# First full version of the adapter-selected MoE feed-forward with residual: hand-synchronised five-engine kernel with low-rank expert products, top-2 routing and a two-block output pass

A Trainium2 kernel in raw Bass, reviewed for correctness before it was run.

## The reference

~~~python
import numpy as np
import jax
import jax.numpy as jnp
def _softmax(x, axis=-1):
    return jax.nn.softmax(x, axis=axis)
def _gelu(x):
    return jax.nn.gelu(x, approximate=True)
def _silu(x):
    return jax.nn.silu(x)
def _sigmoid(x):
    return jax.nn.sigmoid(x)
def _layernorm(x, axis=-1, eps=1e-05):
    m = jnp.mean(x, axis=axis, keepdims=True)
    v = jnp.var(x, axis=axis, keepdims=True)
    return (x - m) / jnp.sqrt(v + eps)
def _scatter_add(tgt, idx, src, axis=0):
    return tgt.at[idx].add(src)
def _segment_sum(src, seg, n):
    return jax.ops.segment_sum(src, seg, n)
kernel_name = 'mk_adaln_ffn_d1_seqx_r4_321f85'
def setup_inputs(seed: int=0):
    np.random.seed(seed)
    _w = jnp.asarray
    def _rec_inputs():
        import jax
        import jax.numpy as jnp
        _rk = jax.random.key(seed)
        x = -0.000125 + 0.9999 * jax.random.normal(jax.random.fold_in(_rk, 1), (8, 256, 1024), jnp.float32)
        _lenS = 256 - jax.random.randint(jax.random.fold_in(_rk, 7), (8,), 0, max(1, 256 // 4) + 1, jnp.int32)
        _lenS2 = 256 - jax.random.randint(jax.random.fold_in(_rk, 8), (8,), 0, max(1, 256 // 4) + 1, jnp.int32)
        itok_B_3_7 = jax.random.randint(jax.random.fold_in(_rk, 11), (8,), 3, 8, jnp.int32)
        return (x, itok_B_3_7)
    x, itok_B_3_7 = _rec_inputs()
    def _L0_cond_setup():
        import jax, jax.numpy as jnp
        import numpy as np
        RANK = 16
        ALPHA = 16.0
        SCALING = ALPHA / RANK
        N_ADAPTERS = 8
        IN_F = 1024
        OUT_F = 1024
        BATCH = 4
        SEQ = 512
        key = jax.random.key(seed)
        kx, ka, kb, ki = jax.random.split(key, 4)
        x = jax.random.normal(kx, (BATCH, SEQ, IN_F), dtype=jnp.float32)
        A = jax.random.normal(ka, (N_ADAPTERS, OUT_F, RANK), dtype=jnp.float32) * 0.02
        B = jax.random.normal(kb, (N_ADAPTERS, RANK, IN_F), dtype=jnp.float32) * 0.02
        adapter_ids = jax.random.randint(ki, (BATCH,), 0, N_ADAPTERS, dtype=jnp.int32)
        return {'x': x, 'A': A, 'B': B, 'adapter_ids': adapter_ids}
    _L0_cond_all = _L0_cond_setup()
    _L0_cond_in = {k: v for k, v in _L0_cond_all.items() if k in ('A', 'B')}
    del _L0_cond_all
    def _L0_ffn_setup():
        import jax, jax.numpy as jnp
        import numpy as np
        TOP_K = 2
        key = jax.random.key(seed)
        k1, k2, k3 = jax.random.split(key, 3)
        B, S, H, O, E = (32, 1, 1024, 1024, 8)
        x = jax.random.normal(k1, (B, S, H), dtype=jnp.float32)
        gate_w = jax.random.normal(k2, (H, E), dtype=jnp.float32) * 0.02
        expert_w = jax.random.normal(k3, (E, H, O), dtype=jnp.float32) * 0.02
        return {'x': x, 'gate_w': gate_w, 'expert_w': expert_w}
    _L0_ffn_all = _L0_ffn_setup()
    _L0_ffn_in = {k: v for k, v in _L0_ffn_all.items() if k in ('gate_w', 'expert_w')}
    del _L0_ffn_all
    return {'x': x, 'itok_B_3_7': itok_B_3_7, 'L0_cond_A': _L0_cond_in['A'], 'L0_cond_B': _L0_cond_in['B'], 'L0_ffn_gate_w': _L0_ffn_in['gate_w'], 'L0_ffn_expert_w': _L0_ffn_in['expert_w']}
def reference(x, itok_B_3_7, L0_cond_A, L0_cond_B, L0_ffn_gate_w, L0_ffn_expert_w):
    import jax
    import jax.numpy as jnp
    def _L0_cond_ref(x, A, B, adapter_ids):
        import jax, jax.numpy as jnp
        import numpy as np
        RANK = 16
        ALPHA = 16.0
        SCALING = ALPHA / RANK
        N_ADAPTERS = 8
        IN_F = 1024
        OUT_F = 1024
        BATCH = 4
        SEQ = 512
        B_sel = B[adapter_ids]
        A_sel = A[adapter_ids]
        Bx = jnp.einsum('bni,bri->bnr', x, B_sel)
        out = jnp.einsum('bnr,bor->bno', Bx, A_sel)
        return out * SCALING
    def _L0_ffn_ref(x, gate_w, expert_w):
        import jax, jax.numpy as jnp
        import numpy as np
        TOP_K = 2
        E = expert_w.shape[0]
        gate_logits = jnp.einsum('bsh,he->bse', x, gate_w)
        top_vals, top_idx = jax.lax.top_k(gate_logits, TOP_K)
        probs = jax.nn.softmax(top_vals, axis=-1)
        onehot = jax.nn.one_hot(top_idx, E, dtype=x.dtype)
        w_e = jnp.einsum('bsk,bske->bse', probs, onehot)
        expert_out = jnp.einsum('bsh,eho->bseo', x, expert_w)
        out = jnp.einsum('bseo,bse->bso', expert_out, w_e)
        return out
    x = x + _L0_ffn_ref(_L0_cond_ref(x, L0_cond_A, L0_cond_B, itok_B_3_7), L0_ffn_gate_w, L0_ffn_expert_w)
    return x
_drawn_inputs = setup_inputs
def setup_inputs(seed=0):
    import zlib
    import numpy as np
    out = dict(_drawn_inputs(seed))
    spreads = {}
    factors = {}
    for name, (base, spread) in spreads.items():
        noise = np.random.default_rng([zlib.crc32(name.encode()), seed]).standard_normal(out[name].shape)
        drawn = base * np.exp(spread * noise) if base else spread * noise
        out[name] = jnp.asarray(drawn.astype(out[name].dtype))
    for name, factor in factors.items():
        out[name] = (out[name] * factor).astype(out[name].dtype)
    return out
~~~

## The kernel

A first version; none has passed the check yet.

The kernel never forms the 1024-wide adapter output. It multiplies each batch's adapter A by every expert's weights once, giving rank-16 products that are regrouped into `M_sb`, and folds the gate into B so that one matmul per token tile yields both the rank-16 projection and the eight gate logits. VectorE picks the top two experts, builds their softmax weights and scales the projection per expert. One 128-deep matmul per token tile and 512-column block then gives the update, which is added to a kept copy of x and stored. Expert products, routing and stores run on separate engines with explicit semaphores and double buffers.

~~~python
from contextlib import ExitStack
import concourse.bass as bass
from concourse import mybir
P = 128
F32 = mybir.dt.float32
I32 = mybir.dt.int32
U32 = mybir.dt.uint32
ALU = mybir.AluOpType
ACT = mybir.ActivationFunctionType
TOP = 2
LANES8 = 8
DMA = 16
G_OPS = 15
GAP_OP = 5
def adaln_ffn(nc, x, ids, A, B, gate_w, W, out):
    NB, S, D = x.shape
    NA, H, R = A.shape
    E = W.shape[0]
    O = W.shape[2]
    J = S // P
    C = D // P
    K = H // P
    N = 512
    BLOCKS = O // N
    HALF = K // 2
    STEPS = BLOCKS * E
    PAIRS = E // 2
    RG = R + E
    assert NB * R == P and E * R == P and NB == E and J == 2 and E == LANES8 and BLOCKS == 2
    x_dram = x.rearrange("b (p j) i -> p b j i", j=J)
    out_dram = out.rearrange("b (p j) o -> p b j o", j=J)
    A_dram = A.rearrange("a (p k) r -> a p (k r)", k=K)
    W_dram = W.rearrange("e (p k) o -> p e k o", k=K)
    gate_dram = gate_w.rearrange("(p k) e -> p (k e)", k=K)
    with ExitStack() as ctx:
        def sb(name, shape, dt=F32):
            return ctx.enter_context(nc.sbuf_tensor(name, shape, dt))
        def bank(name, shape):
            return ctx.enter_context(nc.psum_tensor(name, shape, F32))
        def sem(name):
            return ctx.enter_context(nc.semaphore(name))
        ids_sb = sb("ids_sb", [1, NB], I32)
        ident = sb("ident", [P, P])
        seq_mask = sb("seq_mask", [P, NB])
        expert_no = sb("expert_no", [P, E])
        A_sb = sb("A_sb", [P, NB, K * R])
        A_T = sb("A_T", [P, K, NB * R])
        B_sb = sb("B_sb", [P, D])
        gate_sb = sb("gate_sb", [P, K * E])
        AG_diag = sb("AG_diag", [P, NB, E])
        BG_sb = sb("BG_sb", [P, C, NB, RG])
        x_in = [sb(f"x_in{q}", [P, J, D]) for q in range(2)]
        x_keep = sb("x_keep", [P, NB, J, D])
        xT = [sb(f"xT{j}", [P, C, P]) for j in range(J)]
        W_sb = [sb(f"W_sb{n}", [P, HALF, N]) for n in range(4)]
        P_sb = [sb(f"P_sb{q}", [P, N]) for q in range(2)]
        M_sb = sb("M_sb", [P, BLOCKS * NB, N])
        Bx = [sb(f"Bx{q}", [P, J, RG]) for q in range(2)]
        top = sb("top", [P, J, LANES8])
        top_no = sb("top_no", [P, J, LANES8], U32)
        top_nof = sb("top_nof", [P, J, TOP])
        gap = sb("gap", [P, J])
        exp_gap = sb("exp_gap", [P, J])
        total = sb("total", [P, J])
        prob = sb("prob", [P, J, TOP])
        hot = sb("hot", [P, J, TOP, E])
        w_e = sb("w_e", [P, J, E])
        G = [sb(f"G{q}", [P, J, E, R]) for q in range(2)]
        GT = sb("GT", [P, NB, J * P])
        GT_now = [sb(f"GT_now{q}", [P, J, P]) for q in range(2)]
        ps_P = [bank(f"ps_P{q}", [P, N]) for q in range(2)]
        ps_xT = [bank(f"ps_xT{g}", [P, C // 2, P]) for g in range(2)]
        ps_BL = [bank(f"ps_BL{q}", [P, N]) for q in range(2)]
        ps_F = [bank(f"ps_F{j}", [P, N]) for j in range(J)]
        ps_AG = ps_BL[0]
        ps_GT = ps_BL[1]
        ids_landed = sem("ids_landed")
        gate_landed = sem("gate_landed")
        A_landed = sem("A_landed")
        B_landed = sem("B_landed")
        x_landed = [sem(f"x_landed{q}") for q in range(2)]
        W_landed = [sem(f"W_landed{n}") for n in range(4)]
        M_landed = [sem(f"M_landed{q}") for q in range(2)]
        consts_made = sem("consts_made")
        zeroed = sem("zeroed")
        A_turned = sem("A_turned")
        AG_done = sem("AG_done")
        AG_diag_made = sem("AG_diag_made")
        BG_done = sem("BG_done")
        BG_copied = sem("BG_copied")
        xT_done = sem("xT_done")
        xT_copied = sem("xT_copied")
        x_kept = sem("x_kept")
        BL_done = sem("BL_done")
        routed = sem("routed")
        exp_done = sem("exp_done")
        GT_done = sem("GT_done")
        GT_copied = sem("GT_copied")
        W_used = sem("W_used")
        P_copied = sem("P_copied")
        GT_staged = sem("GT_staged")
        F_done = sem("F_done")
        F_added = sem("F_added")
        stored = sem("stored")
        block = ctx.enter_context(nc.Block())
        @block.sync
        def _(sp):
            sp.dma_start(ids_sb[:], ids.rearrange("(a b) -> a b", a=1)).then_inc(ids_landed, DMA)
            sp.wait_ge(ids_landed, DMA)
            for b in range(NB):
                a = sp.value_load(ids_sb[0:1, b:b + 1], min_val=0, max_val=NA - 1)
                sp.dma_start(A_sb[:, b, :], A_dram[bass.ds(a, 1)].rearrange("a p n -> p (a n)")).then_inc(A_landed, DMA)
                sp.dma_start(B_sb[b * R:(b + 1) * R, :],
                             B[bass.ds(a, 1)].rearrange("a r i -> (a r) i")).then_inc(B_landed, DMA)
            with sp.Fori(0, BLOCKS) as blk:
                for e in range(E):
                    sp.wait_ge(P_copied, blk * E + (e + 1))
                    for b in range(NB):
                        sp.dma_start(M_sb[e * R:(e + 1) * R, bass.ds(blk * NB + b, 1), :],
                                     P_sb[e % 2][b * R:(b + 1) * R, :].rearrange("p (a n) -> p a n", a=1)
                                     ).then_inc(M_landed[e % 2], DMA)
        @block.gpsimd
        def _(pool):
            def load_x(b, q):
                pool.dma_start(x_in[q][:], x_dram[:, bass.ds(b, 1)].rearrange("p b j i -> p (b j) i")
                               ).then_inc(x_landed[q], DMA)
            load_x(0, 0)
            load_x(1, 1)
            nc.gpsimd.memset(ident[:], 0.0).then_inc(zeroed, 1)
            nc.gpsimd.memset(seq_mask[:], 1.0).then_inc(zeroed, 1)
            nc.gpsimd.iota(expert_no[:], pattern=[[1, E]], base=0, channel_multiplier=0,
                           allow_small_or_imprecise_dtypes=True).then_inc(consts_made, 1)
            pool.wait_ge(zeroed, 2)
            nc.gpsimd.affine_select(out=ident[:], in_=ident[:], compare_op=ALU.not_equal, fill=1.0, base=0,
                                    pattern=[[-1, P]], channel_multiplier=1).then_inc(consts_made, 1)
            nc.gpsimd.affine_select(out=seq_mask[:], in_=seq_mask[:], compare_op=ALU.is_ge, fill=0.0, base=0,
                                    pattern=[[-R, NB]], channel_multiplier=1).then_inc(zeroed, 1)
            pool.wait_ge(zeroed, 3)
            nc.gpsimd.affine_select(out=seq_mask[:], in_=seq_mask[:], compare_op=ALU.is_ge, fill=0.0, base=R - 1,
                                    pattern=[[R, NB]], channel_multiplier=-1).then_inc(consts_made, 1)
            def keep_x(trip, q, more):
                b = trip * 2 + q
                pool.wait_ge(x_landed[q], trip * DMA + DMA)
                nc.gpsimd.tensor_copy(x_keep[:, bass.ds(b, 1), :, :].rearrange("p b j i -> p (b j) i"),
                                      x_in[q][:]).then_inc(x_kept, 1)
                if more:
                    pool.wait_ge(x_kept, b + 1)
                    pool.wait_ge(xT_done, b * (2 * J) + 2 * J)
                    load_x(b + 2, q)
            with pool.Fori(0, NB // 2 - 1) as trip:
                for q in range(2):
                    keep_x(trip, q, True)
            for q in range(2):
                keep_x(NB // 2 - 1, q, False)
            def stage_and_store(trip, q, first, blk):
                u = trip * 2 + q
                b = u - blk * NB
                if not first:
                    pool.wait_ge(F_done, (u - 2) * J + J)
                pool.wait_ge(GT_copied, NB if blk else b + 1)
                nc.gpsimd.tensor_copy(GT_now[q][:].rearrange("p j t -> p (j t)"),
                                      GT[:, bass.ds(b, 1), :].rearrange("p b t -> p (b t)")).then_inc(GT_staged, 1)
            def store(trip, q, blk):
                u = trip * 2 + q
                b = u - blk * NB
                pool.wait_ge(F_added, u * J + J)
                pool.dma_start(
                    out_dram[:, bass.ds(b, 1), :, blk * N:(blk + 1) * N].rearrange("p b j n -> p (b j) n"),
                    x_keep[:, bass.ds(b, 1), :, blk * N:(blk + 1) * N].rearrange("p b j n -> p (b j) n")
                ).then_inc(stored, DMA)
            for q in range(2):
                stage_and_store(0, q, True, 0)
            with pool.Fori(1, PAIRS) as trip:
                for q in range(2):
                    stage_and_store(trip, q, False, 0)
                    store(trip - 1, q, 0)
            for q in range(2):
                stage_and_store(PAIRS, q, False, 1)
                store(PAIRS - 1, q, 0)
            with pool.Fori(PAIRS + 1, 2 * PAIRS) as trip:
                for q in range(2):
                    stage_and_store(trip, q, False, 1)
                    store(trip - 1, q, 1)
            for q in range(2):
                store(2 * PAIRS - 1, q, 1)
            pool.wait_ge(stored, BLOCKS * NB * DMA)
        @block.scalar
        def _(act):
            def load_W(step, q, half):
                e = step & (E - 1)
                blk = (step >> 3) & 1
                n = 2 * q + half
                act.dma_start(W_sb[n][:],
                              W_dram[:, bass.ds(e, 1), half * HALF:(half + 1) * HALF, bass.ds(blk * N, N)]
                              .rearrange("p e k o -> p (e k) o")).then_inc(W_landed[n], DMA)
            for half in range(2):
                load_W(0, 0, half)
            act.dma_start(gate_sb[:], gate_dram).then_inc(gate_landed, DMA)
            for half in range(2):
                load_W(1, 1, half)
            def copy_BG():
                for pair, ps in enumerate((ps_P[0], ps_P[1], ps_F[0], ps_F[1])):
                    act.wait_ge(BG_done, pair + 1)
                    v = ps[:, 0:2 * (P + NB * E)].rearrange("p (c n) -> p c n", c=2)
                    for c in range(2):
                        nc.scalar.copy(BG_sb[:, 2 * pair + c, :, 0:R],
                                       v[:, c, 0:P].rearrange("p (b r) -> p b r", b=NB)).then_inc(BG_copied, 1)
                        nc.scalar.copy(BG_sb[:, 2 * pair + c, :, R:RG],
                                       v[:, c, P:P + NB * E].rearrange("p (b e) -> p b e", b=NB)).then_inc(BG_copied, 1)
            def load_ahead(trip, q):
                step = trip * 2 + q
                for half in range(2):
                    act.wait_ge(W_used, step * 2 + (half + 1))
                    load_W(step + 2, q, half)
            def copy_P(trip, q, first):
                step = trip * 2 + q
                act.wait_ge(W_used, step * 2 + 2)
                if not first:
                    act.wait_ge(M_landed[q], trip * (NB * DMA))
                nc.scalar.copy(P_sb[q][:], ps_P[q][:]).then_inc(P_copied, 1)
            def copy_GT(b):
                act.wait_ge(GT_done, b + 1)
                nc.scalar.copy(GT[:, bass.ds(b, 1), :].rearrange("p b t -> p (b t)"),
                               ps_GTs(b)).then_inc(GT_copied, 1)
            def exps(b):
                act.wait_ge(routed, b * G_OPS + GAP_OP)
                nc.scalar.activation(exp_gap[:], gap[:], ACT.Exp).then_inc(exp_done, 1)
            def ps_GTs(b):
                return ps_F[1][:, 0:J * P]
            copy_BG()
            for trip in range(1):
                for q in range(2):
                    load_ahead(trip, q)
                    copy_P(trip, q, True)
                    if q:
                        copy_GT(trip * 2 + q - 1)
                    exps(trip * 2 + q)
            with act.Fori(1, PAIRS) as trip:
                for q in range(2):
                    load_ahead(trip, q)
                    copy_P(trip, q, False)
                    copy_GT(trip * 2 + (q - 1))
                    exps(trip * 2 + q)
            for q in range(2):
                load_ahead(PAIRS, q)
                copy_P(PAIRS, q, False)
                if q == 0:
                    copy_GT(NB - 1)
            with act.Fori(PAIRS + 1, 2 * PAIRS - 1) as trip:
                for q in range(2):
                    load_ahead(trip, q)
                    copy_P(trip, q, False)
            for q in range(2):
                copy_P(2 * PAIRS - 1, q, False)
        @block.vector
        def _(dve):
            dve.wait_ge(A_landed, NB * DMA)
            nc.vector.tensor_copy(A_T[:].rearrange("p k (b r) -> p k b r", b=NB),
                                  A_sb[:].rearrange("p b (k r) -> p k b r", k=K)).then_inc(A_turned, 1)
            dve.wait_ge(AG_done, 1)
            dve.wait_ge(consts_made, 3)
            nc.vector.tensor_tensor(AG_diag[:],
                                    ps_AG[:, 0:E].unsqueeze(1).to_broadcast([P, NB, E]),
                                    seq_mask[:].unsqueeze(2).to_broadcast([P, NB, E]), ALU.mult).then_inc(AG_diag_made, 1)
            def copy_xT(b, j):
                for g in range(2):
                    dve.wait_ge(xT_done, b * (2 * J) + (2 * j + g + 1))
                    nc.vector.tensor_copy(xT[j][:, g * (C // 2):(g + 1) * (C // 2), :],
                                          ps_xT[g][:]).then_inc(xT_copied, 1)
            def route(b, q):
                n = [0]
                def link(ins):
                    n[0] += 1
                    ins.then_inc(routed, 1)
                def linked():
                    dve.wait_ge(routed, b * G_OPS + n[0])
                dve.wait_ge(BL_done, b + 1)
                link(nc.vector.tensor_copy(Bx[q][:], ps_BL[q][:, 0:J * RG].rearrange("p (j n) -> p j n", j=J)))
                linked()
                link(nc.vector.memset(total[:], 1.0))
                for j in range(J):
                    link(nc.vector.max(top[:, j, :], Bx[q][:, j, R:RG]))
                linked()
                link(nc.vector.tensor_tensor(gap[:], top[:, :, 1], top[:, :, 0], ALU.subtract))
                for j in range(J):
                    link(nc.vector.max_index(top_no[:, j, :], top[:, j, :], Bx[q][:, j, R:RG]))
                linked()
                link(nc.vector.tensor_copy(top_nof[:], top_no[:, :, 0:TOP]))
                linked()
                link(nc.vector.tensor_tensor(hot[:].rearrange("p j k e -> p (j k) e"),
                                             expert_no[:].unsqueeze(1).to_broadcast([P, J * TOP, E]),
                                             top_nof[:].rearrange("p j k -> p (j k)").unsqueeze(2)
                                             .to_broadcast([P, J * TOP, E]), ALU.is_equal))
                dve.wait_ge(exp_done, b + 1)
                link(nc.vector.tensor_tensor(total[:], total[:], exp_gap[:], ALU.add))
                linked()
                link(nc.vector.reciprocal(prob[:, :, 0], total[:]))
                linked()
                link(nc.vector.tensor_tensor(prob[:, :, 1], prob[:, :, 0], exp_gap[:], ALU.mult))
                linked()
                link(nc.vector.tensor_tensor(hot[:].rearrange("p j k e -> p (j k) e"),
                                             hot[:].rearrange("p j k e -> p (j k) e"),
                                             prob[:].rearrange("p j k -> p (j k)").unsqueeze(2)
                                             .to_broadcast([P, J * TOP, E]), ALU.mult))
                linked()
                link(nc.vector.tensor_tensor(w_e[:], hot[:, :, 0, :], hot[:, :, 1, :], ALU.add))
                linked()
                for j in range(J):
                    last = nc.vector.tensor_tensor(G[q][:, j, :, :],
                                                   Bx[q][:, j, 0:R].unsqueeze(1).to_broadcast([P, E, R]),
                                                   w_e[:, j, :].unsqueeze(2).to_broadcast([P, E, R]), ALU.mult)
                link(last)
                assert n[0] == G_OPS, n[0]
            def x_work(b, q, first):
                copy_xT(b, 0)
                copy_xT(b, 1)
                route(b, q)
            with dve.Fori(0, NB // 2) as trip:
                for q in range(2):
                    x_work(trip * 2 + q, q, False)
            def add(u, blk):
                b = u - blk * NB
                for j in range(J):
                    dve.wait_ge(F_done, u * J + (j + 1))
                    v = x_keep[:, bass.ds(b, 1), j, blk * N:(blk + 1) * N].rearrange("p b n -> p (b n)")
                    nc.vector.tensor_tensor(v, v, ps_F[j][:], ALU.add).then_inc(F_added, 1)
            dve.wait_ge(x_kept, NB)
            for blk in range(BLOCKS):
                with dve.Fori(blk * NB, (blk + 1) * NB) as u:
                    add(u, blk)
        @block.tensor
        def _(pe):
            A_k = [A_T[:, k, :] for k in range(K)]
            pe.wait_ge(A_turned, 1)
            pe.wait_ge(gate_landed, DMA)
            for k in range(K):
                last = nc.tensor.matmul(ps_AG[:, 0:E], A_k[k], gate_sb[:, k * E:(k + 1) * E],
                                        start=(k == 0), stop=(k == K - 1))
            last.then_inc(AG_done, 1)
            def make_BG():
                pe.wait_ge(B_landed, NB * DMA)
                pe.wait_ge(AG_diag_made, 1)
                for pair, ps in enumerate((ps_P[0], ps_P[1], ps_F[0], ps_F[1])):
                    for c in range(2):
                        chunk = B_sb[:, (2 * pair + c) * P:(2 * pair + c + 1) * P]
                        at = c * (P + NB * E)
                        nc.tensor.matmul(ps[:, at:at + P], chunk, ident[:], start=True, stop=True)
                        last = nc.tensor.matmul(ps[:, at + P:at + P + NB * E], chunk,
                                                AG_diag[:].rearrange("p b e -> p (b e)"), start=True, stop=True)
                    last.then_inc(BG_done, 1)
            def experts_product(trip, q, half, first):
                step = trip * 2 + q
                if half == 0 and not first:
                    pe.wait_ge(P_copied, step - 1)
                n = 2 * q + half
                pe.wait_ge(W_landed[n], trip * DMA + DMA)
                for k in range(HALF):
                    kk = half * HALF + k
                    last = nc.tensor.matmul(ps_P[q][:], A_k[kk], W_sb[n][:, k, :],
                                            start=(kk == 0), stop=(kk == K - 1))
                last.then_inc(W_used, 1)
            def x_transposes(b, q, j, first):
                if j == 0:
                    pe.wait_ge(x_landed[q], (b >> 1) * DMA + DMA)
                for g in range(2):
                    if not first:
                        pe.wait_ge(xT_copied, b * (2 * J) + (2 * j + g - 1))
                    for c in range(C // 2):
                        cc = g * (C // 2) + c
                        last = nc.tensor.transpose(ps_xT[g][:, c, :], x_in[q][:, j, cc * P:(cc + 1) * P], ident[:])
                    last.then_inc(xT_done, 1)
            def x_products(b, q, j, first):
                pe.wait_ge(xT_copied, b * (2 * J) + (2 * j + 2))
                if j == 0 and not first:
                    pe.wait_ge(routed, (b - 2) * G_OPS + 1)
                for c in range(C):
                    last = nc.tensor.matmul(ps_BL[q][:, j * RG:(j + 1) * RG], xT[j][:, c, :],
                                            BG_sb[:, c, bass.ds(b, 1), :].rearrange("p b n -> p (b n)"),
                                            start=(c == 0), stop=(c == C - 1))
                if j:
                    last.then_inc(BL_done, 1)
            def g_transposes(b, q, first):
                pe.wait_ge(routed, b * G_OPS + G_OPS)
                if not first:
                    pe.wait_ge(GT_copied, b)
                for j in range(J):
                    last = nc.tensor.transpose(ps_F[1][:, j * P:(j + 1) * P],
                                               G[q][:, j, :, :].rearrange("p e r -> p (e r)"), ident[:])
                last.then_inc(GT_done, 1)
            def x_step(trip, q, first):
                b = trip * 2 + q
                x_transposes(b, q, 0, first and q == 0)
                if first and q == 0:
                    make_BG()
                    pe.wait_ge(BG_copied, 4 * (C // 2))
                experts_product(trip, q, 0, first)
                x_products(b, q, 0, first)
                x_transposes(b, q, 1, False)
                experts_product(trip, q, 1, first)
                x_products(b, q, 1, first)
                if not (first and q == 0):
                    g_transposes(b - 1, 1 - q, first)
            pe.wait_ge(consts_made, 3)
            for q in range(2):
                x_step(0, q, True)
            with pe.Fori(1, PAIRS) as trip:
                for q in range(2):
                    x_step(trip, q, False)
            def final(trip, q, blk, first):
                u = trip * 2 + q
                pe.wait_ge(GT_staged, u + 1)
                for j in range(J):
                    if not first:
                        pe.wait_ge(F_added, u * J + (j + 1 - J))
                    nc.tensor.matmul(ps_F[j][:], GT_now[q][:, j, :],
                                     M_sb[:, bass.ds(u, 1), :].rearrange("p b n -> p (b n)"),
                                     start=True, stop=True).then_inc(F_done, 1)
            def expert_step(trip, q):
                for half in range(2):
                    experts_product(trip, q, half, False)
            expert_step(PAIRS, 0)
            g_transposes(NB - 1, 1, False)
            for q in range(2):
                pe.wait_ge(M_landed[q], PAIRS * NB * DMA)
            pe.wait_ge(GT_copied, NB)
            final(0, 0, 0, True)
            expert_step(PAIRS, 1)
            final(0, 1, 0, False)
            with pe.Fori(1, PAIRS) as trip:
                for q in range(2):
                    expert_step(trip + PAIRS, q)
                    final(trip, q, 0, False)
            for q in range(2):
                pe.wait_ge(M_landed[q], 2 * PAIRS * NB * DMA)
            with pe.Fori(PAIRS, 2 * PAIRS) as trip:
                for q in range(2):
                    final(trip, q, 1, False)
def kernel(x, itok_B_3_7, L0_cond_A, L0_cond_B, L0_ffn_gate_w, L0_ffn_expert_w):
    import numpy as np
    import concourse.bacc as bacc
    from concourse.bass_utils import run_bass_kernel_spmd
    nc = bacc.Bacc("TRN2", target_bir_lowering=False, num_devices=1)
    given = {"x": x, "ids": itok_B_3_7, "A": L0_cond_A, "B": L0_cond_B, "gate_w": L0_ffn_gate_w,
             "W": L0_ffn_expert_w}
    arrays, args = {}, []
    for name, a in given.items():
        a = np.ascontiguousarray(a)
        arrays[f"{name}_dram"] = a
        args.append(nc.dram_tensor(f"{name}_dram", a.shape, mybir.dt.from_np(a.dtype), kind="ExternalInput").ap())
    result = nc.dram_tensor("out_dram", arrays["x_dram"].shape, F32, kind="ExternalOutput").ap()
    adaln_ffn(nc, *args, result)
    r = run_bass_kernel_spmd(nc, [arrays], core_ids=[0])
    return r.results[0]["out_dram"]
~~~

## The check

The check is the build for the chip, then a run in the instruction-level simulator with its race detector on. The run must end, and the outputs must be finite and agree with the reference within bounds. The ways it can end:

A. it passes
B. a data race: two accesses to the same memory (SBUF, PSUM or DRAM) that nothing orders, a PSUM bank conflict among them
C. a semaphore race: a wait that different increments can meet, or an increment or clear that is not ordered with a wait and can change what the wait sees
D. deadlock or hang: instructions wait on each other for ever, whether the build finds the cycle, the simulator stops, or the run times out
E. NaN or inf turns up in an output or on the way
F. wrong values: finite, but they differ from the reference by more than the check allows
G. a read of memory that was never written or still holds another tile's data, or an access out of bounds
H. the build refuses the kernel: no space, an operand or instruction that the hardware rules do not allow, or a check of the builder such as low-precision accumulation
I. the chip stops the program with an error

## The review, before the run

**PSUM banks.** Eight banks are allocated and five are reused for other work.
- `ps_BL[0]` first holds the gate product. `make_BG` waits `AG_diag_made` before any `x_products` write.
- `ps_P` and `ps_F` hold the BG pairs. PE waits `BG_copied` at `4 * (C // 2)` = 16, and `copy_BG` makes 4·2·2 = 16 increments.
- `ps_F[1]` also takes the G transposes. `g_transposes(b)` waits `GT_copied >= b`, and PE waits `GT_copied >= NB` before the first `final`.
- `ps_P[q]` at step s waits `P_copied >= s-1`, which is the copy of step s-2.
- `ps_xT[g]` use number 4b+2j+g waits `xT_copied` one past its previous use.
- `ps_BL[q]` waits `routed >= (b-2)*15+1`, the Bx copy.

The Trainium skill's PSUM page says a starting matmul clears written-bits over the whole bank but leaves the data. The two groups in `ps_BL[q]` run one after the other, and the halves of a `ps_P` group have only other banks' matmuls between them. No partial sum is lost.

**Route chain.** The linked operations are copy, memset, 2 max, subtract, 2 max_index, cast, equality, add, reciprocal, product, scale, sum and the last G, so 15. Subtract is the fifth, matching `GAP_OP`. The skill's VectorE page warns that same-engine read-after-write needs a wait, and every dependent pair has a `linked()` between. `total` is set at op 2 and read at op 10, after the wait for 8. Only the second G write is linked; the first precedes it on the same in-order queue. `exp_gap` is rewritten only after `routed >= b*15+5`, when the previous route has finished.

**Buffers in flight.**
- `x_in[q]` is reloaded after `x_kept >= b+1` and `xT_done >= 4b+4`.
- `xT[j]` is overwritten after transposes that PE issues behind the last `x_products` of b-1.
- `G[q]` of b is written after `BL_done >= b+1`, which PE raises after `g_transposes(b-2)`.
- `W_sb[n]` is reloaded after its own `W_used` count. Load-ahead covers steps 0..13, loading 2..15.
- `P_sb[q]` is rewritten after `M_landed[q] >= trip*128`, eight DMAs of 16 per earlier step of that parity. Step 8 cannot add to `M_landed[0]` before 512 is reached, so PE's wait for 512 is unambiguous; the final 1024 is the total.
- `GT_now[q]` is rewritten after `F_done >= (u-2)*2+2`.
- `x_keep` is added to only after `x_kept >= 8` and stored after `F_added >= 2u+2`. The two blocks use disjoint columns. `stored` ends at 16·16 = 256.

**Deadlock.** ACT runs load-ahead, `copy_P(b)`, `copy_GT(b-1)`, `exps(b)`. `copy_GT(b-1)` needs the end of PE's step b, which needs route b-1, hence `exps(b-1)`, issued one iteration earlier. Route b then gets `exps(b)`. At the changeover, PE does step 8, `g_transposes(7)`, then `final(0)`. ACT's step-9 load-ahead waits on work after `final(0)` that needs only `GT_staged` and `M_landed`. No cycle appears.

**Layout and values.** A, W and gate all split h as `(p k)` with k = 8. B chunks and x transposes use the same contiguous 128 columns. `AG_diag` masks row p to batch p//16, so BG holds B·(A·gate) per batch. Softmax as 1/(1+e^gap) is right, and e^gap is at most 1. `M_sb` rows are (e r), matching the transpose of G. Fp32 reassociation could flip only a nearly exact tie. Every byte read is written first: `M_sb` gets all 128 rows for each of 16 slots.

**Space.** About 192,300 bytes per partition, under the roughly 208 KiB usable.

**Least trusted place.** The builder's treatment of `W_dram[:, bass.ds(e, 1), ..., bass.ds(blk * N, N)]`, with `step & (E - 1)` and `step >> 3` on a loop register, and of merges such as `"p e k o -> p (e k) o"`, whose size-one dimension has an unrelated stride. The code alone does not close this. The many register-based PE operands add some allocation pressure.

Chances: A 0.69, B 0.06, C 0.04, D 0.04, E 0.01, F 0.04, G 0.02, H 0.09, I 0.01.
Forecast: A.

## The result

The version passed the check.

## Why

The version passed: the build, the simulated run with the race detector on, and the comparison of values all held. No variant with a part left out is shown, so the slips below are traced from the code and not run.

**Shared semaphore for eight regroup copies.** SP starts eight DMAs per expert step on `M_landed[e % 2]`. ACT rewrites `P_sb[q]` only after `act.wait_ge(M_landed[q], trip * (NB * DMA))`, which is 128 per earlier step of that parity and thus the full total of everything started. At trip 4 the wait is 512, so steps 8 and 9 cannot add increments before the first four steps of their parity have landed. That also keeps PE's wait for `PAIRS * NB * DMA` = 512 unambiguous. Without the ACT wait, `P_sb[q]` could change under a DMA, and step-8 increments could help to meet PE's 512.

**The bank `ps_F[1]` with three uses.** It holds the fourth BG pair, then the G transposes, then the final product. PE passes from the first to the second behind `pe.wait_ge(BG_copied, 4 * (C // 2))` = 16, which equals the 4·2·2 copies. Successive transposes wait for `GT_copied` to reach `b`. The final product waits for `pe.wait_ge(GT_copied, NB)`. Without that last wait, the j=1 matmul of `final(0, 0, 0, True)` could overwrite batch 7's transposes while ACT copies them.

**ACT order.** Within an iteration `copy_GT` stands before `exps(trip * 2 + q)`. It copies the previous batch, whose exponential was issued one iteration earlier. Had it copied batch b, ACT would wait at `GT_done >= b+1`. PE's `g_transposes(b)` would wait for the full `routed` count. VectorE would wait for `exp_done`, whose increment comes from `exps(b)`, later in ACT's own order. That is a hang.

**Route chain.** There are 15 linked operations. The subtraction is number 5, which `GAP_OP` names, and number 15 gates the transposes. With `GAP_OP` at 4, ACT could read `gap` before the subtraction wrote it. `assert n[0] == G_OPS` guards the total but not the position of the subtraction.

**x buffers.** Reload of `x_in[q]` waits for both `x_kept >= b+1` and `xT_done >= 4b+4`. Each covers one reader, GpSimd or PE. Dropping either leaves a load racing with a reader.

**Output adds.** `final` waits for `F_added >= u * J + (j + 1 - J)`. For u=1 and j=0 this is 1, the add of u=0 and j=0 from the same bank. Stores wait for `F_added >= 2u+2`. A second-block add touches other columns than a first-block store.

**Values.** `A_T` and the W and gate tiles split h as `(p k)` in the same way. `M_sb` rows are `(e r)`, matching the transposed `G`. `AG_diag` keeps each batch's 16 rows separate. A different split on one operand would pair unrelated h rows and give finite wrong values.

**Builder.** The register expressions `step & (E - 1)` and `(step >> 3) & 1`, the dynamic slices and the size-one merges were accepted and gave right addresses. The code alone did not settle this; the pass does.

The evidence does not settle how close any top-2 choice came to flipping, the size of the numerical error, or which waits are redundant.

## On a chip

The Trainium skill's page "ScalarE: Activation LUTs" measures up to 165 ULP for exp on inputs in [1, 2), a range the non-positive `gap` does not enter, and computes up to 187 ULP over [-10, 10], which is likely small beside the routing weights' own scale here, but no chip run is shown. How the fp32 matmuls round on silicon, which matters for near-tied gate logits, is likewise open, and nothing shown covers it.

## The review in hindsight

The forecast was right. What decided it was closing each reuse with a number: 16 BG copies against the wait of 16, 15 linked operations with the subtraction fifth, 512 on `M_landed` as the full total of four steps, and 256 on `stored`. The space sum of about 192,300 bytes also holds when added again.

The least trusted place was well chosen. The register shifts and masks and the size-one merges were the part that reading the kernel could not close, and the 0.09 on a build refusal reflected that.

There is one small flaw in the deadlock paragraph. It says that the work before ACT's step-9 load-ahead can proceed "needs only `GT_staged` and `M_landed`". PE also stands at `pe.wait_ge(GT_copied, NB)` before `final(0, 0, 0, True)`, and ACT itself raises that count. The step-9 waits on `P_copied` and `W_landed` are left out too, but ACT has issued what meets them by the end of its step 7. The conclusion survives because `copy_GT(NB - 1)` comes under `if q == 0`, before ACT's step-9 load-ahead, and PE issues `g_transposes(NB - 1, 1, False)` before that wait. Had that copy stood after the step-9 load-ahead, the two engines would have blocked each other, so this wait deserved its own line.

## What to carry to other kernels

When several DMAs share one semaphore, check that every wait asks for the full total of the DMAs up to one point, and that nothing later can be started before that total is reached. When one PSUM bank serves several phases, find the wait at each change of use and compare its number with the counted increments. When an engine's loop both feeds a chain and collects its result, check that the result being collected was fed by a step that stands earlier in that engine's own order.
